# A change to a kernel

A Trainium2 kernel in raw Bass. Each change is traced through the code before it is run; then its result is given, and at the end why.

## The inputs

From the reference program:

~~~python
kernel_name = 'mk_conv_seq_d2_conv_nhwc512_r4_d6e3ec'
~~~

The reference program's inputs, by name, type and shape:

~~~text
x: float32 [8, 32, 32, 128]
L0_conv_ln_scale: float32 [128]
L0_conv_ln_bias: float32 [128]
L0_conv_w_qkv: float32 [128, 384]
L0_conv_b_qkv: float32 [384]
L0_conv_w_out: float32 [128, 128]
L0_conv_b_out: float32 [128]
L1_conv_Win: float32 [128, 128]
L1_conv_b_in: float32 [128]
L1_conv_Wq: float32 [128, 128]
L1_conv_Wk: float32 [128, 128]
L1_conv_Wv: float32 [128, 128]
L1_conv_g1: float32 [128]
L1_conv_be1: float32 [128]
L1_conv_g2: float32 [128]
L1_conv_be2: float32 [128]
L1_conv_Wf1: float32 [128, 256]
L1_conv_bf1: float32 [256]
L1_conv_Wf2: float32 [256, 128]
L1_conv_bf2: float32 [128]
L1_conv_Wout: float32 [128, 128]
L1_conv_bout: float32 [128]
~~~

## The kernel

This version passes the check below. Parts that the changes do not touch are left out, as marked.

~~~python
import concourse.bass as bass
from concourse import mybir
from contextlib import ExitStack
P = 128
IMAGES, SIDE, C = 8, 32, 128
T = SIDE * SIDE
TILES = T // P
HALF = 512
HEADS, HD = 8, 16
PAIRS = HEADS // 2
PARTS = 3
ROWS1 = PARTS * 2 * HD
MROW = PARTS * HD
STEPS = PAIRS * TILES
POOL = 4
GRID = SIDE // POOL
POS = GRID * GRID
TOPK = 16
FF = 2 * C
SCALE = HD ** -0.5
SAFE_SQUARES = 60 / SCALE * 2 / 1.02
LN0_EPS, LN1_EPS = 1e-6, 1e-3
RSQRT_MAGIC = float(0x5F3759DF)
AT_LN0, AT_XN, AT_Q, AT_K, AT_V, AT_TOKX = 2, (8, 10), (11, 12), (13, 14), (15, 16), (18, 19)
AT_BOUND, AT_FLAG = (20, 21, 24, 26), 27
AT_AT, AT_TOK, AT_T, AT_Q1, AT_PK, AT_SC, AT_RT, AT_RB = 2, 4, 7, 7, 9, (11, 12, 13, 14), 15, 16
AT_SEL, AT_S2, AT_E2, AT_PT, AT_TOK2, AT_TT2, AT_T2 = 17, 18, 18, 20, 21, 23, 27
AT_FF, AT_GELU, AT_OUT = (28, 29), 29, (30, 31)
WARM = {AT_TOK: 4, AT_T: 28, AT_PK: 8, AT_SC[0]: 36, AT_SEL: 8, AT_PT: 16, AT_T2: 22, AT_OUT[0]: 8}
WAKE = 24
BEFORE = 15
AFTER = 38
TURNS_0 = PAIRS - 1 + BEFORE
TURNS = PAIRS + BEFORE
KQ_TURN = 6 + sum(TILES * j + 1 <= AT_K[1] for j in range(1, PAIRS))
V_TURN = 8 + sum(TILES * j + 1 <= AT_V[1] for j in range(1, PAIRS))
BEFORE_STEPS = 21
AFTER_STEPS = 45
FIRST_STEPS = 17
def two_layers(nc, x, ln_scale, ln_bias, w_qkv, b_qkv, w_out, b_out, Win, b_in, Wq, Wk, Wv, g1, be1, g2, be2,
               Wf1, bf1, Wf2, bf2, Wout, bout, out):
    fp32, f32r, bf16, i32 = mybir.dt.float32, mybir.dt.float32r, mybir.dt.bfloat16, mybir.dt.int32
    ALU = mybir.AluOpType
    ACT = mybir.ActivationFunctionType
    AX = mybir.AxisListType
# ... lines 46 to 48 left out
    with ExitStack() as ctx:
        def sb(name, shape, dt=fp32):
            return ctx.enter_context(nc.sbuf_tensor(name, shape, dt))
        def sem(name):
            return ctx.enter_context(nc.semaphore(name))
# ... lines 54 to 64 left out
        tok_bias, out_bias = sb("tok_bias", [P, C]), sb("out_bias", [P, C])
        win_sum, all_ones = sb("win_sum", [P, C]), sb("all_ones", [P, P])
        ident = sb("ident", [P, P])
        head_mask = sb("head_mask", [P, HEADS])
        below = sb("below", [POS, POS])
        iota_i, iota_f = sb("iota_i", [POS, TOPK], i32), sb("iota_f", [POS, TOPK])
        ones_row, ones_col = sb("ones_row", [1, POS]), sb("ones_col", [P, 1])
        X, xn = sb("X", [P, TILES, C]), sb("xn", [P, TILES, C])
        xhT, xnT = sb("xhT", [P, T]), sb("xnT", [P, T])
        squares, head_mask_b = sb("squares", [P, 2, T], bf16), sb("head_mask_b", [P, HEADS], bf16)
        peak, above, flag = sb("peak", [HEADS, 8]), sb("above", [P, 1]), sb("flag", [1, 1], i32)
        st0, ln0 = sb("st0", [P, TILES, 6]), sb("ln0", [P, 8, TILES])
        tokx_new, tokx = sb("tokx_new", [P, TILES, C]), sb("tokx", [P, TILES, C])
        qh, ql, kh, kl = (sb(n, [P, T], f32r) for n in ("qh", "ql", "kh", "kl"))
        v_new = sb("v_new", [P, TILES, C])
        Qs = sb("Qs", [P, PAIRS, T], f32r)
        Ks = sb("Ks", [P, PAIRS, T], f32r)
# ... lines 82 to 105 left out
        S = ctx.enter_context(nc.psum_tensor("S", [P, 2, T], fp32))
        O = ctx.enter_context(nc.psum_tensor("O", [P, HALF], fp32))
        A = ctx.enter_context(nc.psum_tensor("A", [P, HALF], fp32))
        BC = [ctx.enter_context(nc.psum_tensor(f"BC{i}", [P, HALF], fp32)) for i in range(2)]
        qkv_in, fold_in, weights_in = sem("qkv_in"), sem("fold_in"), sem("weights_in")
        first_filled = sem("first_filled")
        first_act, first_dve = sem("first_act"), sem("first_dve")
        first_steps = sem("first_steps")
        consts = sem("consts")
        vsetup = sem("vsetup")
# ... lines 116 to 120 left out
        a_filled, a_drained = sem("a_filled"), sem("a_drained")
# ... lines 122 to 124 left out
        before_done = sem("before_done")
        att_done = sem("att_done")
        after_done = sem("after_done")
        squares_first, squares_ready = sem("squares_first"), sem("squares_ready")
# ... lines 129 to 138 left out
        out_done = sem("out_done")
        sp_passed, pool_passed, pe_passed, dve_passed = sem("sp_passed"), sem("pool_passed"), sem("pe_passed"), sem("dve_passed")
        STACK_DMAS = 2 * (2 * PARTS + 1)
        MAX_TILES = HEADS * TILES
        QKV_DMAS, FOLD_DMAS, WEIGHT_DMAS = 6, 8, 10 + PARTS
        STACK1_DMAS = PAIRS * PARTS
        FIRST_FLAG, FIRST_DVE = 11, 13
        FIRST = [A, O, BC[0], BC[1], S[:, 0, 0:HALF], S[:, 0, HALF:T], S[:, 1, 0:HALF], S[:, 1, HALF:T]]
        def next_turn(turns):
            turns[1] += 1
            return turns[0] + turns[1]
        def half(t, h):
            return t[:, h * HALF:(h + 1) * HALF]
        def tiles4(t, h):
            return t[:, 4 * h:4 * h + 4, :]
        def flat4(t, h):
            return tiles4(t, h).rearrange("p a c -> p (a c)")
        def wait_for_flag(eng, base):
            if isinstance(base, int) and base == 0:
                eng.wait_ge(first_dve, FIRST_FLAG)
            else:
                eng.wait_ge(a_drained, base)
        block = ctx.enter_context(nc.Block())
        @block.sync
        def _(sp):
            def load_x(n):
                if not (isinstance(n, int) and n == 0):
                    sp.wait_ge(xn_ready, n)
                src = x_v[n] if isinstance(n, int) else x_v[bass.ds(n, 1)].rearrange("o p t c -> (o p) t c")
                sp.dma_start(X[:, :, :], src).then_inc(x_in, 16)
# ... lines 169 to 186 left out
            def row_maximum(n):
                sp.wait_ge(mneg_ready, n + 1)
                for h in range(HEADS):
                    r = 64 * (h % 2) + MROW
                    sp.dma_start(Qs[r:r + 1, h // 2, :].rearrange("o (t q) -> o t q", t=TILES).bitcast(fp32),
                                 mneg[h * TILES:(h + 1) * TILES, :].bitcast(fp32)).then_inc(mrow_in, 16)
            def stack1(n):
                for part, q in enumerate((q1h, q1h, q1l)):
                    if part == 0:
                        for h in range(2):
                            sp.wait_ge(b_drained[h], n * (AFTER // 2) + 4)
                    if part == 2:
                        sp.wait_ge(q1l_ready, n + 1)
                    for j in range(PAIRS):
                        r = 2 * HD * j
                        sp.dma_start(Q1s[2 * HD * part:2 * HD * (part + 1), j, :].bitcast(fp32), q[r:r + 2 * HD, :].bitcast(fp32))\
                            .then_inc(q1_stacked, 16)
            def store(n):
                dst = out_v[n] if isinstance(n, int) else out_v[bass.ds(n, 1)].rearrange("o p t c -> (o p) t c")
                for h in range(2):
                    sp.wait_ge(b_drained[h], (n + 1) * (AFTER // 2))
                    sp.dma_start(dst[:, 4 * h:4 * h + 4, :], tiles4(Y, h)).then_inc(out_done, 16)
# ... lines 209 to 219 left out
            def key_ones(j):
                for a in range(2):
                    r = 64 * a + MROW
                    sp.dma_start(Ks[r:r + 1, j, :].bitcast(fp32), k_ones[:, :]).then_inc(stack_in[j], 16)
# ... lines 224 to 234 left out
            def image(n, base, first=False, last=False, load=True):
                wait_for_flag(sp, base)
                sp.sem_inc(sp_passed, 1)
                with sp.If(sp.value_load(flag[0:1, 0:1], min_val=0, max_val=HEADS) > 0):
                    row_maximum(n)
                with sp.Else():
                    sp.sem_inc(mrow_in, 16 * HEADS)
                k_turn = base + (0 if first else 1) + KQ_TURN
                if load and not last:
                    load_x(n + 2)
                if not first:
                    stack1(n - 1)
                if not last:
                    for j in range(PAIRS - 1):
                        stack(n + 1, j, a_drained, k_turn - 2, k_turn)
                if not first:
                    store(n - 1)
                if not last:
                    stack(n + 1, PAIRS - 1, a_drained, k_turn - 2, k_turn)
# ... lines 254 to 262 left out
        def _(pool):
            def wait(signal, value):
                pool.wait_ge(signal, value)
                pool.sem_inc(pool_passed, 1)
            def step(n, ins):
                ins.then_inc(consts, 1)
                pool.wait_ge(consts, n)
# ... lines 270 to 284 left out
            def normalise(dst, src, ln, ready, need, done):
                wait(ready, need)
                for t in range(TILES):
                    ins = pool.tensor_scalar(dst[:, t, :], src[:, t, :], ln[:, 0, t:t + 1], ln[:, 1, t:t + 1],
                                             ALU.subtract, ALU.mult)
                ins.then_inc(done, 1)
            def place_v(n, j, v_drained, turns):
                wait(v_drained, turns)
                if not (isinstance(n, int) and n == 0):
                    wait(pv_done, STEPS * (n - 1) + TILES * (j + 1))
                pool.tensor_copy(Va[:, :, 2 * j:2 * j + 2, 0:HD],
                                 v_new[:, :, 2 * HD * j:2 * HD * (j + 1)].rearrange("p t (h d) -> p t h d", h=2))\
                    .then_inc(va_ready, 1)
            def means_share(n):
                wait(fold_added, 3)
                wait(ln0_ready, n + 1)
                if not (isinstance(n, int) and n == 0):
                    wait(tokx_moved, n)
                for t in range(TILES):
                    ins = pool.tensor_scalar(tokx_new[:, t, :], win_sum[:, :], ln0[:, 0, t:t + 1], None, ALU.mult)
                ins.then_inc(means_ready, 1)
            def square(n, k_turn):
                wait(a_drained, k_turn)
                for i, part in enumerate((qh, kh)):
                    ins = pool.tensor_tensor(squares[:, i, :], part[:, :].bitcast(fp32), part[:, :].bitcast(fp32), ALU.mult)
                ins.then_inc(squares_ready, 1)
            def q1_rest(n):
                wait(b_drained[0], n * (AFTER // 2) + 4)
                wait(b_drained[1], n * (AFTER // 2) + 4)
                if not (isinstance(n, int) and n == 0):
                    wait(q1_stacked, 16 * STACK1_DMAS * n)
                pool.tensor_tensor(q1l[:, :], q1T[:, :], q1h[:, :].bitcast(fp32), ALU.subtract).then_inc(q1l_ready, 1)
# ... lines 317 to 319 left out
            def image(n, base, first=False, last=False):
                v_turn = base + (0 if first else 1) + V_TURN
                if not first:
                    place_v(n, PAIRS - 1, a_drained, base)
                    wait(b_drained[1], (n - 1) * (AFTER // 2) + 2)
                if first:
                    wait(first_dve, FIRST_DVE)
                else:
                    wait(a_drained, base)
                pool.tensor_tensor(tokx[:, :, :], tokx_new[:, :, :], tok_bias[:, :].unsqueeze(1).to_broadcast([P, TILES, C]),
                                   ALU.add).then_inc(tokx_moved, 1)
                if not last:
                    normalise(xn, X, ln0, ln0_ready, n + 2, xn_ready)
                if not first:
                    q1_rest(n - 1)
                if not last:
                    square(n + 1, v_turn - V_TURN + KQ_TURN)
                    means_share(n + 1)
                    place_v(n + 1, 0, a_drained, v_turn)
                    place_v(n + 1, 1, a_drained, v_turn)
                    place_v(n + 1, 2, a_drained, v_turn)
# ... lines 341 to 346 left out
        def _(pe):
            def b_turn(n, k):
                b, before = k % 2, n * (AFTER // 2) + k // 2
                if not (isinstance(before, int) and before == 0):
                    pe.wait_ge(b_drained[b], before)
                return BC[b], b_filled[b]
            def b_ready(n, k):
                pe.wait_ge(b_drained[k % 2], n * (AFTER // 2) + k // 2 + 1)
            def a_turn(turns):
                k = next_turn(turns)
                if not (isinstance(k, int) and k == 1):
                    pe.wait_ge(a_drained, k - 1)
            def before_tasks(n, turns, s):
                if s in AT_XN:
                    h = AT_XN.index(s)
                    pe.wait_ge(xn_ready, n + 1)
                    a_turn(turns)
                    for t in range(4):
                        mm = pe.transpose(A[:, t * P:(t + 1) * P], xn[:, 4 * h + t, :], ident[:, :])
                    mm.then_inc(a_filled, 1)
                if s in AT_Q + AT_K:
                    c, h = (0, AT_Q.index(s)) if s in AT_Q else (C, AT_K.index(s))
                    a_turn(turns)
                    pe.matmul(A[:, :], wqkv_s[:, c:c + C], half(xnT, h), start=True, stop=True).then_inc(a_filled, 1)
                if s in AT_V:
                    a_turn(turns)
                    by_token(A, a_filled, [(xnT, wqkv_s[:, 2 * C:3 * C])], AT_V.index(s))
                if s in AT_TOKX:
                    a_turn(turns)
                    by_token(A, a_filled, [(xhT, win_s[:, :])], AT_TOKX.index(s))
                if s in AT_BOUND:
                    i, h = divmod(AT_BOUND.index(s), 2)
                    pe.wait_ge(squares_ready, n)
                    a_turn(turns)
                    pe.matmul(A[0:HEADS, :], head_mask_b[:, :], squares[:, i, h * HALF:(h + 1) * HALF],
                              start=True, stop=True).then_inc(a_filled, 1)
                if s == AT_FLAG:
                    pe.wait_ge(before_done, n * BEFORE_STEPS)
                    a_turn(turns)
                    pe.matmul(A[0:1, 0:1], above[:, :], ones_col[:, :], start=True, stop=True).then_inc(a_filled, 1)
            def row_maxima(n):
                for j in range(PAIRS):
                    pe.wait_ge(stack_in[j], 32 + 16 * STACK_DMAS * (n + 1))
                if not (isinstance(n, int) and n == 0):
                    pe.wait_ge(probs_ready, 2 * STEPS * n)
                for t in range(TILES):
                    for h in range(HEADS):
                        k = t * HEADS + h
                        if not (isinstance(n, int) and n == 0 and k < 2):
                            pe.wait_ge(max_drained, MAX_TILES * n + k - 1)
                        r = 64 * (h % 2)
                        for c in range(2):
                            mm = pe.matmul(S[:, k % 2, c * HALF:(c + 1) * HALF],
                                           Qs[r:r + MROW, h // 2, t * P:(t + 1) * P],
                                           Ks[r:r + MROW, h // 2, c * HALF:(c + 1) * HALF], start=True, stop=True)
                        mm.then_inc(max_filled, 1)
                pe.wait_ge(max_drained, MAX_TILES * (n + 1))
                pe.sem_inc(pe_passed, 1)
                pe.transpose(S[0:MAX_TILES, 0, 0:P], mx[:, :], ident[:, :]).then_inc(max_turned, 1)
                pe.wait_ge(mneg_ready, n + 1)
                pe.wait_ge(mrow_in, 16 * HEADS * (n + 1))
            def scores(n, s, c):
                j, kb = s // TILES, s % TILES
                before = 2 * STEPS * n + 2 * s + c - 1
                if not (isinstance(before, int) and before <= 0):
                    pe.wait_ge(probs_ready, before)
                if kb == 0 and c == 0:
                    pe.wait_ge(stack_in[j], 32 + 16 * STACK_DMAS * (n + 1))
                for a in range(2):
                    head = slice(64 * a, 64 * a + MROW + 1)
                    mm = pe.matmul(S[:, c, a * HALF:(a + 1) * HALF], Ks[head, j, kb * P:(kb + 1) * P],
                                   Qs[head, j, c * HALF:(c + 1) * HALF], start=True, stop=True)
                mm.then_inc(scores_ready, 1)
            def weighted(n, s):
                j, kb = s // TILES, s % TILES
# ... lines 422 to 426 left out
                for a in range(2):
                    for c in range(2):
                        r = 32 * (2 * a + c)
                        mm = pe.matmul(O[r:r + 32, :], Va[:, kb, 2 * j + a, :], Pr[:, s % 2, c, a * HALF:(a + 1) * HALF],
                                       start=(kb == 0), stop=(kb == TILES - 1))
                mm.then_inc(pv_done, 1)
            def turn_o(n, j, turns):
                pe.wait_ge(o_copied, PAIRS * n + j + 1)
                a_turn(turns)
                for t in range(4):
                    mm = pe.transpose(A[:, t * P:(t + 1) * P], Ot[:, t * P:(t + 1) * P], ident[:, :])
                mm.then_inc(a_filled, 1)
            def turn4(bank, filled, src, h):
                for t in range(4):
                    mm = pe.transpose(bank[:, t * P:(t + 1) * P], src[:, 4 * h + t, :], ident[:, :])
                mm.then_inc(filled, 1)
            def by_token(bank, filled, pairs, h):
                for t in range(4):
                    c = (4 * h + t) * P
                    for i, (lhs, w) in enumerate(pairs):
                        mm = pe.matmul(bank[:, t * P:(t + 1) * P], lhs[:, c:c + P], w, start=(i == 0),
                                       stop=(i == len(pairs) - 1))
                mm.then_inc(filled, 1)
            def after_tasks(n, s, attn_turn):
# ... lines 451 to 524 left out
                if s in AT_FF:
                    f = AT_FF.index(s)
                    for h in range(2):
                        b_ready(n, 30 + h)
                        bank, filled = b_turn(n, 32 + 2 * f + h)
                        pe.matmul(bank[:, :], wf1_s[:, f * C:(f + 1) * C], half(tT, h), start=True, stop=True)\
                            .then_inc(filled, 1)
                if s == AT_GELU:
                    for h in range(2):
# ... lines 534 to 538 left out
                if s in AT_OUT:
                    h = AT_OUT.index(s)
                    for f in range(2):
                        pe.wait_ge(gelu_ready, 2 * n + 1 + f)
                        for t in range(4):
                            c = (4 * h + t) * P
                            mm = pe.matmul(BC[h][:, t * P:(t + 1) * P], hT[:, f, c:c + P], w2o[:, f, :],
                                           start=False, stop=(t == 3 and f == 1))
                    mm.then_inc(b_filled[h], 1)
            def by_token_first(bank, lhs, w, h):
                by_token(bank, first_filled, [(lhs, w)], h)
# ... lines 550 to 556 left out
            for i in range(4):
                if i < 2:
                    pe.wait_ge(first_act, 1 + i)
                pe.matmul(FIRST[4 + i], wqkv_s[:, i // 2 * C:(i // 2 + 1) * C], half(xnT, i % 2), start=True, stop=True)\
                    .then_inc(first_filled, 1)
            pe.wait_ge(fold_in, 16 * FOLD_DMAS)
            pe.transpose(BC[0][:, 0:P], wo_s[:, :], ident[:, :])
            pe.transpose(BC[0][:, P:2 * P], wf2_s[:, 0, :], ident[:, :])
            pe.transpose(BC[0][:, 2 * P:3 * P], wf2_s[:, 1, :], ident[:, :]).then_inc(folded, 1)
            for h in range(2):
                by_token_first(FIRST[h], xnT, wqkv_s[:, 2 * C:3 * C], h)
# ... lines 568 to 570 left out
            pe.matmul(BC[1][:, 2 * C:3 * C], wT[:, 2, :], wout_s[:, :], start=True, stop=True).then_inc(folded, 1)
            pe.matmul(BC[0][:, 0:C], vecB[:, 0, :], win_s[:, :], start=True, stop=True)
            pe.matmul(BC[0][:, C:2 * C], vecB[:, 1, :], wout_s[:, :], start=True, stop=True)
            pe.wait_ge(vsetup, 1)
            pe.matmul(BC[0][:, 2 * C:3 * C], all_ones[:, :], win_s[:, :], start=True, stop=True).then_inc(folded, 1)
            pe.wait_ge(vsetup, 2)
            for i in range(4):
                pe.wait_ge(squares_first, 1 + i // 2)
                pe.matmul(FIRST[4 + i][0:HEADS, :], head_mask_b[:, :], squares[:, i // 2, i % 2 * HALF:(i % 2 + 1) * HALF],
                          start=True, stop=True).then_inc(first_filled, 1)
            pe.wait_ge(first_dve, 10)
            pe.wait_ge(first_steps, FIRST_STEPS)
            pe.matmul(FIRST[4][0:1, 0:1], above[:, :], ones_col[:, :], start=True, stop=True).then_inc(first_filled, 1)
            pe.wait_ge(fold_added, 3)
            pe.wait_ge(fold_copied, 3)
            for h in range(2):
                by_token_first(BC[h], xhT, win_s[:, :], h)
            def image(n, base, first=False, last=False):
                wait_for_flag(pe, base)
                pe.sem_inc(pe_passed, 1)
                with pe.If(pe.value_load(flag[0:1, 0:1], min_val=0, max_val=HEADS) > 0):
                    row_maxima(n)
                with pe.Else():
                    pe.sem_inc(max_filled, MAX_TILES)
                    pe.sem_inc(max_turned, 1)
                turns = [base, 0]
                for s in range(STEPS):
                    scores(n, s, 0)
                    scores(n, s, 1)
                    if s > 0:
                        weighted(n, s - 1)
                    elif not first:
                        weighted(n - 1, STEPS - 1)
                    if s == 1 and not first:
                        turn_o(n - 1, PAIRS - 1, turns)
                    if s > 1 and s % TILES == 1:
                        turn_o(n, s // TILES - 1, turns)
                    if not last:
                        before_tasks(n + 1, turns, s)
                    if not first:
                        after_tasks(n - 1, s, base + 1)
            image(0, 0, first=True)
            pe.wait_ge(weights_in, 16 * WEIGHT_DMAS)
            pe.wait_ge(first_dve, FIRST_DVE)
            with pe.Fori(1, IMAGES - 1) as n:
                image(n, TURNS_0 + (n - 1) * TURNS)
# ... lines 617 to 627 left out
        def _(act):
            def drain_a(turns):
                k = next_turn(turns)
                act.wait_ge(a_filled, k)
            def drain_b(n, k):
                act.wait_ge(b_filled[k % 2], n * (AFTER // 2) + k // 2 + 1)
                return BC[k % 2], b_drained[k % 2]
            def exps(n, s, c):
                act.wait_ge(scores_ready, 2 * STEPS * n + 2 * s + c + 1)
                used = STEPS * n + s - 1
                if c == 0 and not (isinstance(used, int) and used <= 0):
                    act.wait_ge(pv_done, used)
                act.activation(Pr[:, s % 2, c, :], S[:, c, :], ACT.Exp, scale=SCALE).then_inc(probs_ready, 1)
            def before_tasks(n, turns, s):
                if s in AT_XN:
                    h = AT_XN.index(s)
                    drain_a(turns)
                    act.activation(half(xhT, h), A[:, :], ACT.Copy)
                    act.activation(half(xnT, h), A[:, :], ACT.Identity, bias=LNB, scale=LNS).then_inc(a_drained, 1)
                for _ in range((AT_Q + AT_K + AT_V + AT_TOKX + AT_BOUND + (AT_FLAG,)).count(s)):
                    next_turn(turns)
            def after_tasks(n, s):
                if s in (AT_T, AT_T2):
                    g, be, k0 = (G1, BE1, 4) if s == AT_T else (G2, BE2, 30)
                    for h in range(2):
                        bank, drained = drain_b(n, k0 + h)
                        act.activation(half(tT, h), bank[:, :], ACT.Identity, bias=be, scale=g).then_inc(drained, 1)
                if s == AT_Q1:
                    if not (isinstance(n, int) and n == 0):
                        act.wait_ge(q1_stacked, 16 * STACK1_DMAS * n)
                    for h in range(2):
                        bank, drained = drain_b(n, 6 + h)
                        act.activation(half(q1T, h), bank[:, :], ACT.Copy)
                        act.activation(half(q1h, h), bank[:, :], ACT.Copy).then_inc(drained, 1)
                if s in (AT_PT, AT_TT2):
                    dst, k0 = {AT_PT: (E2T, 24), AT_TT2: (tok2T, 28)}[s]
                    for h in range(2):
                        bank, drained = drain_b(n, k0 + h)
                        act.activation(half(dst, h), bank[:, :], ACT.Copy).then_inc(drained, 1)
                if s == AT_S2:
                    for h in range(2):
                        act.wait_ge(b_drained[h], n * (AFTER // 2) + 12)
                        g = slice(TILES * HEADS // 2 * h, TILES * HEADS // 2 * (h + 1))
                        act.activation(E2[:, g, :], E2[:, g, :], ACT.Exp, scale=SCALE).then_inc(e2_exp, 1)
                if s == AT_GELU:
                    for f in range(2):
                        for h in range(2):
                            act.wait_ge(b_drained[h], n * (AFTER // 2) + 17 + f)
                        act.activation(hT[:, f, :], hT[:, f, :], ACT.Gelu).then_inc(gelu_ready, 1)
            act.wait_ge(fold_in, 16 * FOLD_DMAS)
            act.wait_ge(consts, 2)
            act.activation(vecB[:, 0, :], ident[:, :], ACT.Identity, bias=BO, scale=0.0)
            act.activation(vecB[:, 1, :], ident[:, :], ACT.Identity, bias=BF2, scale=0.0).then_inc(fold_copied, 1)
            act.wait_ge(qkv_in, 16 * QKV_DMAS)
            for h in range(2):
                act.wait_ge(first_filled, 1 + h)
                act.activation(half(xnT, h), FIRST[6 + h][:, :], ACT.Identity, bias=LNB, scale=LNS)
                act.activation(half(xhT, h), FIRST[6 + h][:, :], ACT.Copy).then_inc(first_act, 1)
            for i in range(4):
                act.wait_ge(first_filled, 3 + i)
                act.activation(half(kh if i >= 2 else qh, i % 2), FIRST[4 + i][:, :], ACT.Identity, bias=BK if i >= 2 else BQ)\
                    .then_inc(first_hi, 1)
            act.wait_ge(folded, 1)
            act.activation(wT[:, :, :].rearrange("p a c -> p (a c)"), BC[0][:, 0:3 * P], ACT.Copy).then_inc(fold_copied, 1)
            for i, part in enumerate((qh, kh)):
# ... lines 693 to 696 left out
                act.wait_ge(first_hi, 2 + 2 * i)
                act.wait_ge(first_dve, 2 + 2 * i)
                act.activation(squares[:, i, :], part[:, :].bitcast(fp32), ACT.Square).then_inc(squares_first, 1)
            def image(n, base, first=False, last=False):
                turns = [base, 0]
                for s in range(STEPS):
                    exps(n, s, 0)
                    exps(n, s, 1)
                    if (s == 1 and not first) or (s > 1 and s % TILES == 1):
                        next_turn(turns)
                    if not last:
                        before_tasks(n + 1, turns, s)
                    if not first:
                        after_tasks(n - 1, s)
# ... lines 711 to 718 left out
        def _(dve):
            def step(own, ins):
                ins.then_inc(own[0], 1)
                own[2] += 1
                dve.wait_ge(own[0], own[1] + own[2])
            def drain_a(turns):
                dve.wait_ge(a_filled, next_turn(turns))
            def drain_b(n, k):
                dve.wait_ge(b_filled[k % 2], n * (AFTER // 2) + k // 2 + 1)
                return BC[k % 2], b_drained[k % 2]
# ... lines 729 to 753 left out
            def drain_tokx(bank, h):
                for i in range(4):
                    t = 4 * h + i
                    ins = dve.scalar_tensor_tensor(out=tokx_new[:, t, :], in0=bank[:, i * C:(i + 1) * C],
                                                   scalar=ln0[:, 6, t:t + 1], in1=tokx_new[:, t, :], op0=ALU.mult, op1=ALU.add)
                return ins
            def drain_qk(own, bank, is_k, h):
                hi, lo, bias = (kh, kl, BK) if is_k else (qh, ql, BQ)
                step(own, dve.tensor_scalar(half(hi, h), bank, bias, None, ALU.add))
                return dve.scalar_tensor_tensor(out=half(lo, h), in0=bank, scalar=bias, in1=half(hi, h).bitcast(fp32),
                                                op0=ALU.add, op1=ALU.subtract)
            def drain_v(bank, h):
                return dve.tensor_tensor(tiles4(v_new, h), bank[:, :].rearrange("p (t c) -> p t c", t=4),
                                         rows[:, 0:1, :].to_broadcast([P, 4, C]), ALU.add)
            def bound(own):
                step(own, dve.tensor_reduce(peak[:, 4:6], peak[:, 0:4].rearrange("h (i c) -> h i c", i=2), AX.X, ALU.max))
                step(own, dve.tensor_tensor(peak[:, 6:7], peak[:, 4:5], peak[:, 5:6], ALU.add))
                step(own, dve.tensor_scalar(above[0:HEADS, :], peak[:, 6:7], SAFE_SQUARES, None, ALU.is_gt))
            def before_tasks(n, turns, own, s):
                if s in AT_XN:
                    next_turn(turns)
                if s == AT_LN0:
                    dve.wait_ge(x_in, 16 * (n + 1))
                    layer_norm(own, X, st0, ln0, LN0_EPS, ln0_ready, deviation=True)
                if s in AT_Q + AT_K:
                    h = AT_Q.index(s) if s in AT_Q else AT_K.index(s)
                    if s == AT_Q[0]:
                        for j in range(PAIRS):
                            dve.wait_ge(stack_in[j], 32 + 16 * STACK_DMAS * n)
                    drain_a(turns)
                    drain_qk(own, A[:, :], s in AT_K, h).then_inc(a_drained, 1)
                if s in AT_V:
                    dve.wait_ge(va_ready, PAIRS * n)
                    drain_a(turns)
                    drain_v(A, AT_V.index(s)).then_inc(a_drained, 1)
                if s in AT_TOKX:
                    h = AT_TOKX.index(s)
                    dve.wait_ge(means_ready, n + 1)
                    drain_a(turns)
                    drain_tokx(A, h).then_inc(a_drained, 1)
                if s in AT_BOUND:
                    i = AT_BOUND.index(s)
                    drain_a(turns)
                    dve.tensor_reduce(peak[:, i:i + 1], A[0:HEADS, :], AX.X, ALU.max).then_inc(a_drained, 1)
                if s == AT_BOUND[3]:
                    dve.wait_ge(a_drained, turns[0] + turns[1])
                    bound(own)
                if s == AT_FLAG:
                    dve.wait_ge(mrow_in, 16 * HEADS * n)
                    drain_a(turns)
                    dve.tensor_copy(flag[:, :], A[0:1, 0:1]).then_inc(a_drained, 1)
            def row_maxima(n):
                for t in range(TILES):
                    for h in range(HEADS):
                        k = t * HEADS + h
                        dve.wait_ge(max_filled, MAX_TILES * n + k + 1)
                        dve.tensor_reduce(mx[:, h * TILES + t:h * TILES + t + 1], S[:, k % 2, :], AX.X, ALU.max)\
                            .then_inc(max_drained, 1)
                dve.wait_ge(max_turned, n + 1)
                dve.tensor_scalar(mneg[:, :], S[0:MAX_TILES, 0, 0:P], -1.0, None, ALU.mult).then_inc(mneg_ready, 1)
            def copy_o(n, j):
                dve.wait_ge(pv_done, STEPS * n + TILES * (j + 1))
                dve.tensor_copy(Ot[:, :], O[:, :]).then_inc(o_copied, 1)
            def divide_o(n, j, turns, own):
                drain_a(turns)
                o = A[:, :].rearrange("p (t a c e) -> p t a c e", t=4, a=2, c=2)
                r = rden[:, :].rearrange("p (t a c) -> p t a c", t=4, a=2)
                step(own, dve.reciprocal(rden[:, :].rearrange("p (u o) -> p u o", o=1),
                                        A[:, :].rearrange("p (u e) -> p u e", e=32)[:, :, HD:HD + 1]))
                for c in range(2):
                    ins = dve.tensor_tensor(
                        attn[:, 4 * c:4 * c + 4, 2 * HD * j:2 * HD * (j + 1)].rearrange("p t (a d) -> p t a d", a=2),
                        o[:, :, :, c, 0:HD], r[:, :, :, c:c + 1].to_broadcast([P, 4, 2, HD]), ALU.mult)
                ins.then_inc(a_drained, 1)
            def normal_form(own, src):
                layer_norm(own, src, st1, ln1, LN1_EPS, after_done)
                own[2] += 1
                dve.wait_ge(own[0], own[1] + own[2])
                for t in range(TILES):
                    ins = dve.tensor_scalar(that[:, t, :], src[:, t, :], ln1[:, 0, t:t + 1], ln1[:, 1, t:t + 1],
                                            ALU.subtract, ALU.mult)
                    if t % 4 == 3:
                        ins.then_inc(that_ready, 1)
            def after_tasks(n, own, s):
# ... lines 838 to 841 left out
                if s == AT_TOK:
                    dve.wait_ge(tokx_moved, n + 1)
                    for h in range(2):
                        bank, drained = drain_b(n, 2 + h)
                        dve.tensor_tensor(flat4(tok, h), bank[:, :], flat4(tokx, h), ALU.add).then_inc(drained, 1)
                        dve.wait_ge(drained, n * (AFTER // 2) + 2)
                    normal_form(own, tok)
                if s == AT_T:
                    for h in range(2):
                        dve.wait_ge(b_drained[h], n * (AFTER // 2) + 3)
                        fields = pooled[:, POS // 2 * h:POS // 2 * (h + 1)]
                        step(own, dve.tensor_reduce(fields.rearrange("p (y x) -> p y x", x=GRID),
                                                    half(tT, h).rearrange("p (y a x b) -> p y x a b", y=GRID // 2, a=POOL, x=GRID),
                                                    AX.XY, ALU.add))
                        dve.tensor_scalar(fields, fields, 1.0 / POOL ** 2, None, ALU.mult).then_inc(pooled_ready, 1)
                if s == AT_PK:
                    bank, drained = drain_b(n, 8)
                    keys = bank[0:ROWS1, 0:PAIRS * POS].rearrange("p (j k) -> p j k", j=PAIRS)
                    def place(rows1, part):
                        for a in range(2):
                            ins = dve.tensor_scalar(K1s[rows1, :, a, :], part[rows1, :, :].bitcast(fp32),
                                                    pair_mask[rows1, a:a + 1], None, ALU.mult)
                        return ins
# ... lines 865 to 887 left out
                if s == AT_RB:
                    bank, drained = drain_b(n, 19)
                    dve.tensor_copy(rB[:, :], bank[0:POS, 0:POS]).then_inc(drained, 1)
                    dve.wait_ge(drained, n * (AFTER // 2) + 10)
                    step(own, dve.tensor_tensor(rsel[:, :], rB[:, :], ident[0:POS, 0:POS], ALU.mult))
# ... lines 893 to 898 left out
                    dve.tensor_scalar(hot[:, :, :], iota_f[:, :].unsqueeze(1).to_broadcast([POS, HEADS, TOPK]),
                                      rank[:, 0:1], None, ALU.is_equal).then_inc(hot_ready, 1)
                if s == AT_SEL:
                    mask = head_mask[:, :].unsqueeze(2)
# ... lines 903 to 908 left out
                G = TILES * HEADS // 2
# ... lines 910 to 925 left out
                if s == AT_TOK2:
                    for h in range(2):
                        bank, drained = drain_b(n, 26 + h)
                        dve.tensor_tensor(flat4(tok2, h), bank[:, :], flat4(tok, h), ALU.add).then_inc(drained, 1)
                        dve.wait_ge(drained, n * (AFTER // 2) + 14)
                    normal_form(own, tok2)
# ... lines 932 to 937 left out
                if s in AT_OUT:
                    h = AT_OUT.index(s)
                    if h == 0 and not (isinstance(n, int) and n == 0):
                        dve.wait_ge(out_done, 2 * 16 * n)
                    bank, drained = drain_b(n, 36 + h)
                    dve.tensor_tensor(tiles4(Y, h), bank[:, :].rearrange("p (t c) -> p t c", t=4),
                                      out_bias[:, :].unsqueeze(1).to_broadcast([P, 4, C]), ALU.add).then_inc(drained, 1)
            dve.memset(all_ones[:, :], 1.0)
            dve.memset(ones_row[:, :], 1.0)
            dve.memset(ones_col[:, :], 1.0)
            dve.memset(above[:, :], 0.0)
            dve.memset(no_maximum, 0.0)
            dve.memset(k_ones[:, :], 1.0).then_inc(vsetup, 1)
            dve.wait_ge(consts, 11)
            dve.tensor_copy(head_mask_b[:, :], head_mask[:, :])
            dve.tensor_copy(iota_f[:, :], iota_i[:, :]).then_inc(vsetup, 1)
            own = [first_steps, 0, 0]
            dve.wait_ge(x_in, 16)
            layer_norm(own, X, st0, ln0, LN0_EPS, ln0_ready, deviation=True)
            dve.wait_ge(ln0_ready, 1)
            for t in range(TILES):
# ... lines 959 to 963 left out
            for i in range(4):
                hi, lo, bias = (kh, kl, BK) if i >= 2 else (qh, ql, BQ)
                dve.wait_ge(first_filled, 3 + i)
                dve.wait_ge(first_hi, 1 + i)
                dve.scalar_tensor_tensor(out=half(lo, i % 2), in0=FIRST[4 + i], scalar=bias, in1=half(hi, i % 2).bitcast(fp32),
                                         op0=ALU.add, op1=ALU.subtract).then_inc(first_dve, 1)
            for h in range(2):
                dve.wait_ge(first_filled, 7 + h)
                drain_v(FIRST[h], h).then_inc(first_dve, 1)
            dve.wait_ge(fold_in, 16 * FOLD_DMAS)
            dve.wait_ge(folded, 3)
            dve.tensor_tensor(tok_bias[:, :], BC[0][:, 0:C], rows[:, 1, :], ALU.add).then_inc(fold_added, 1)
            dve.tensor_tensor(out_bias[:, :], BC[0][:, C:2 * C], rows[:, 2, :], ALU.add).then_inc(fold_added, 1)
            dve.tensor_copy(win_sum[:, :], BC[0][:, 2 * C:3 * C]).then_inc(fold_added, 1)
            for i in range(4):
                dve.wait_ge(first_filled, 9 + i)
                dve.tensor_reduce(peak[:, i:i + 1], FIRST[4 + i][0:HEADS, :], AX.X, ALU.max).then_inc(first_dve, 1)
            dve.wait_ge(first_dve, 10)
            bound(own)
            assert own[2] == FIRST_STEPS
            dve.wait_ge(first_filled, 13)
            dve.tensor_copy(flag[:, :], FIRST[4][0:1, 0:1]).then_inc(first_dve, 1)
            dve.wait_ge(means_ready, 1)
            for h in range(2):
                dve.wait_ge(first_filled, 14 + h)
                drain_tokx(BC[h], h).then_inc(first_dve, 1)
            def image(n, base, first=False, last=False):
                wait_for_flag(dve, base)
                dve.sem_inc(dve_passed, 1)
                with dve.If(dve.value_load(flag[0:1, 0:1], min_val=0, max_val=HEADS) > 0):
                    row_maxima(n)
                with dve.Else():
                    dve.sem_inc(max_drained, MAX_TILES)
                    dve.sem_inc(mneg_ready, 1)
                turns = [base, 0]
                own_b = [before_done, n * BEFORE_STEPS, 0]
                own_a = [after_done, (n - 1) * AFTER_STEPS if not first else 0, 0]
                own_o = [att_done, n * PAIRS - (0 if first else 1), 0]
                for s in range(STEPS):
                    if s == 0 and not first:
                        copy_o(n - 1, PAIRS - 1)
                    if s > 0 and s % TILES == 0:
                        copy_o(n, s // TILES - 1)
                    if s == 1 and not first:
                        divide_o(n - 1, PAIRS - 1, turns, own_o)
                    if s > 1 and s % TILES == 1:
                        divide_o(n, s // TILES - 1, turns, own_o)
                    if not last:
                        before_tasks(n + 1, turns, own_b, s)
                    if not first:
                        after_tasks(n - 1, own_a, s)
                assert last or own_b[2] == BEFORE_STEPS
                assert first or own_a[2] == AFTER_STEPS
# ... lines 1017 to 1027 left out
_INS = ['x', 'L0_conv_ln_scale', 'L0_conv_ln_bias', 'L0_conv_w_qkv', 'L0_conv_b_qkv', 'L0_conv_w_out', 'L0_conv_b_out',
# ... lines 1029 to 1031 left out
_OUTS = [((8, 32, 32, 128), 'float32')]
def kernel(**inputs):
# ... lines 1034 to 1039 left out
    for name in _INS:
        a = _np.ascontiguousarray(inputs[name])
        arrays[f"in_{name}_dram"] = a
        args.append(nc.dram_tensor(f"in_{name}_dram", a.shape, _mybir.dt.from_np(a.dtype), kind="ExternalInput").ap())
    for i, (shape, dtype) in enumerate(_OUTS):
        dt = _mybir.dt.from_np(_np.dtype(dtype))
        args.append(nc.dram_tensor(f"out_{i}_dram", shape, dt, kind="ExternalOutput").ap())
# ... lines 1047 to 1051 left out
~~~

## The check

Each version is built for the chip and then run in the instruction-level simulator with its race detector on. The run must end, and the outputs must be finite and agree with the reference within bounds. A version can fail by a data race, a semaphore race, a deadlock, NaN or inf, wrong values, a read of memory that it has not written, or a refusal by the build. The simulator fills memory that was never written with NaN and refuses most reads of bytes that still belong to an earlier tile.

## Change 1, to the kernel above

~~~diff
--- before.py
+++ after.py
@@ -22,21 +22,21 @@
 LN0_EPS, LN1_EPS = 1e-6, 1e-3
 RSQRT_MAGIC = float(0x5F3759DF)
 AT_LN0, AT_XN, AT_Q, AT_K, AT_V, AT_TOKX = 2, (8, 10), (11, 12), (13, 14), (15, 16), (18, 19)
-AT_BOUND, AT_FLAG = (20, 21, 24, 26), 27
+AT_BOUND, AT_FLAG = 20, 22
 AT_AT, AT_TOK, AT_T, AT_Q1, AT_PK, AT_SC, AT_RT, AT_RB = 2, 4, 7, 7, 9, (11, 12, 13, 14), 15, 16
 AT_SEL, AT_S2, AT_E2, AT_PT, AT_TOK2, AT_TT2, AT_T2 = 17, 18, 18, 20, 21, 23, 27
 AT_FF, AT_GELU, AT_OUT = (28, 29), 29, (30, 31)
 WARM = {AT_TOK: 4, AT_T: 28, AT_PK: 8, AT_SC[0]: 36, AT_SEL: 8, AT_PT: 16, AT_T2: 22, AT_OUT[0]: 8}
 WAKE = 24
-BEFORE = 15
+BEFORE = 12
 AFTER = 38
 TURNS_0 = PAIRS - 1 + BEFORE
 TURNS = PAIRS + BEFORE
 KQ_TURN = 6 + sum(TILES * j + 1 <= AT_K[1] for j in range(1, PAIRS))
 V_TURN = 8 + sum(TILES * j + 1 <= AT_V[1] for j in range(1, PAIRS))
-BEFORE_STEPS = 21
+BEFORE_STEPS = 22
 AFTER_STEPS = 45
-FIRST_STEPS = 17
+FIRST_STEPS = 18
 def two_layers(nc, x, ln_scale, ln_bias, w_qkv, b_qkv, w_out, b_out, Win, b_in, Wq, Wk, Wv, g1, be1, g2, be2,
                Wf1, bf1, Wf2, bf2, Wout, bout, out):
     fp32, f32r, bf16, i32 = mybir.dt.float32, mybir.dt.float32r, mybir.dt.bfloat16, mybir.dt.int32
@@ -68,11 +68,11 @@
         head_mask = sb("head_mask", [P, HEADS])
         below = sb("below", [POS, POS])
         iota_i, iota_f = sb("iota_i", [POS, TOPK], i32), sb("iota_f", [POS, TOPK])
-        ones_row, ones_col = sb("ones_row", [1, POS]), sb("ones_col", [P, 1])
+        ones_row = sb("ones_row", [1, POS])
         X, xn = sb("X", [P, TILES, C]), sb("xn", [P, TILES, C])
         xhT, xnT = sb("xhT", [P, T]), sb("xnT", [P, T])
-        squares, head_mask_b = sb("squares", [P, 2, T], bf16), sb("head_mask_b", [P, HEADS], bf16)
-        peak, above, flag = sb("peak", [HEADS, 8]), sb("above", [P, 1]), sb("flag", [1, 1], i32)
+        squares, head_mask_b = sb("squares", [P, 2, T], bf16), sb("head_mask_b", [P, 32], bf16)
+        peak, prow, flag = sb("peak", [P, 1]), sb("prow", [1, 256]), sb("flag", [1, 1], i32)
         st0, ln0 = sb("st0", [P, TILES, 6]), sb("ln0", [P, 8, TILES])
         tokx_new, tokx = sb("tokx_new", [P, TILES, C]), sb("tokx", [P, TILES, C])
         qh, ql, kh, kl = (sb(n, [P, T], f32r) for n in ("qh", "ql", "kh", "kl"))
@@ -142,7 +142,7 @@
         MAX_TILES = HEADS * TILES
         QKV_DMAS, FOLD_DMAS, WEIGHT_DMAS = 6, 8, 10 + PARTS
         STACK1_DMAS = PAIRS * PARTS
-        FIRST_FLAG, FIRST_DVE = 11, 13
+        FIRST_FLAG, FIRST_DVE = 8, 10
         FIRST = [A, O, BC[0], BC[1], S[:, 0, 0:HALF], S[:, 0, HALF:T], S[:, 1, 0:HALF], S[:, 1, HALF:T]]
         def next_turn(turns):
             turns[1] += 1
@@ -356,6 +356,13 @@
                 k = next_turn(turns)
                 if not (isinstance(k, int) and k == 1):
                     pe.wait_ge(a_drained, k - 1)
+            def sums_of_squares(bank, filled):
+                for i in range(2):
+                    for h in range(2):
+                        r = 32 * (2 * i + h)
+                        mm = pe.matmul(bank[r:r + 32, :], head_mask_b[:, :], squares[:, i, h * HALF:(h + 1) * HALF],
+                                       start=True, stop=True)
+                mm.then_inc(filled, 1)
             def before_tasks(n, turns, s):
                 if s in AT_XN:
                     h = AT_XN.index(s)
@@ -374,16 +381,13 @@
                 if s in AT_TOKX:
                     a_turn(turns)
                     by_token(A, a_filled, [(xhT, win_s[:, :])], AT_TOKX.index(s))
-                if s in AT_BOUND:
-                    i, h = divmod(AT_BOUND.index(s), 2)
+                if s == AT_BOUND:
                     pe.wait_ge(squares_ready, n)
                     a_turn(turns)
-                    pe.matmul(A[0:HEADS, :], head_mask_b[:, :], squares[:, i, h * HALF:(h + 1) * HALF],
-                              start=True, stop=True).then_inc(a_filled, 1)
+                    sums_of_squares(A, a_filled)
                 if s == AT_FLAG:
-                    pe.wait_ge(before_done, n * BEFORE_STEPS)
                     a_turn(turns)
-                    pe.matmul(A[0:1, 0:1], above[:, :], ones_col[:, :], start=True, stop=True).then_inc(a_filled, 1)
+                    pe.transpose(A[0:1, 0:P], peak[:, :], ident[:, :]).then_inc(a_filled, 1)
             def row_maxima(n):
                 for j in range(PAIRS):
                     pe.wait_ge(stack_in[j], 32 + 16 * STACK_DMAS * (n + 1))
@@ -574,13 +578,10 @@
             pe.wait_ge(vsetup, 1)
             pe.matmul(BC[0][:, 2 * C:3 * C], all_ones[:, :], win_s[:, :], start=True, stop=True).then_inc(folded, 1)
             pe.wait_ge(vsetup, 2)
-            for i in range(4):
-                pe.wait_ge(squares_first, 1 + i // 2)
-                pe.matmul(FIRST[4 + i][0:HEADS, :], head_mask_b[:, :], squares[:, i // 2, i % 2 * HALF:(i % 2 + 1) * HALF],
-                          start=True, stop=True).then_inc(first_filled, 1)
-            pe.wait_ge(first_dve, 10)
-            pe.wait_ge(first_steps, FIRST_STEPS)
-            pe.matmul(FIRST[4][0:1, 0:1], above[:, :], ones_col[:, :], start=True, stop=True).then_inc(first_filled, 1)
+            pe.wait_ge(squares_first, 2)
+            sums_of_squares(FIRST[4], first_filled)
+            pe.wait_ge(first_dve, 7)
+            pe.transpose(FIRST[5][0:1, 0:P], peak[:, :], ident[:, :]).then_inc(first_filled, 1)
             pe.wait_ge(fold_added, 3)
             pe.wait_ge(fold_copied, 3)
             for h in range(2):
@@ -644,7 +645,7 @@
                     drain_a(turns)
                     act.activation(half(xhT, h), A[:, :], ACT.Copy)
                     act.activation(half(xnT, h), A[:, :], ACT.Identity, bias=LNB, scale=LNS).then_inc(a_drained, 1)
-                for _ in range((AT_Q + AT_K + AT_V + AT_TOKX + AT_BOUND + (AT_FLAG,)).count(s)):
+                for _ in range((AT_Q + AT_K + AT_V + AT_TOKX + (AT_BOUND, AT_FLAG)).count(s)):
                     next_turn(turns)
             def after_tasks(n, s):
                 if s in (AT_T, AT_T2):
@@ -765,10 +766,14 @@
             def drain_v(bank, h):
                 return dve.tensor_tensor(tiles4(v_new, h), bank[:, :].rearrange("p (t c) -> p t c", t=4),
                                          rows[:, 0:1, :].to_broadcast([P, 4, C]), ALU.add)
-            def bound(own):
-                step(own, dve.tensor_reduce(peak[:, 4:6], peak[:, 0:4].rearrange("h (i c) -> h i c", i=2), AX.X, ALU.max))
-                step(own, dve.tensor_tensor(peak[:, 6:7], peak[:, 4:5], peak[:, 5:6], ALU.add))
-                step(own, dve.tensor_scalar(above[0:HEADS, :], peak[:, 6:7], SAFE_SQUARES, None, ALU.is_gt))
+            def bound(own, row):
+                both = prow[:, 0:P].rearrange("o (i h e) -> o i h e", i=2, h=2)
+                larger = prow[:, P:P + 64].rearrange("o (i e) -> o i e", i=2)
+                step(own, dve.tensor_copy(prow[:, 0:P], row))
+                step(own, dve.tensor_tensor(larger, both[:, :, 0, :], both[:, :, 1, :], ALU.max))
+                step(own, dve.tensor_tensor(prow[:, 192:224], prow[:, P:P + 32], prow[:, P + 32:P + 64], ALU.add))
+                step(own, dve.tensor_reduce(prow[:, 224:225], prow[:, 192:224], AX.X, ALU.max))
+                return dve.tensor_scalar(flag[:, :], prow[:, 224:225], SAFE_SQUARES, None, ALU.is_gt)
             def before_tasks(n, turns, own, s):
                 if s in AT_XN:
                     next_turn(turns)
@@ -791,17 +796,13 @@
                     dve.wait_ge(means_ready, n + 1)
                     drain_a(turns)
                     drain_tokx(A, h).then_inc(a_drained, 1)
-                if s in AT_BOUND:
-                    i = AT_BOUND.index(s)
+                if s == AT_BOUND:
                     drain_a(turns)
-                    dve.tensor_reduce(peak[:, i:i + 1], A[0:HEADS, :], AX.X, ALU.max).then_inc(a_drained, 1)
-                if s == AT_BOUND[3]:
-                    dve.wait_ge(a_drained, turns[0] + turns[1])
-                    bound(own)
+                    dve.tensor_reduce(peak[:, :], A[:, :], AX.X, ALU.max).then_inc(a_drained, 1)
                 if s == AT_FLAG:
                     dve.wait_ge(mrow_in, 16 * HEADS * n)
                     drain_a(turns)
-                    dve.tensor_copy(flag[:, :], A[0:1, 0:1]).then_inc(a_drained, 1)
+                    bound(own, A[0:1, 0:P]).then_inc(a_drained, 1)
             def row_maxima(n):
                 for t in range(TILES):
                     for h in range(HEADS):
@@ -944,12 +945,11 @@
                                       out_bias[:, :].unsqueeze(1).to_broadcast([P, 4, C]), ALU.add).then_inc(drained, 1)
             dve.memset(all_ones[:, :], 1.0)
             dve.memset(ones_row[:, :], 1.0)
-            dve.memset(ones_col[:, :], 1.0)
-            dve.memset(above[:, :], 0.0)
+            dve.memset(head_mask_b[:, :], 0.0)
             dve.memset(no_maximum, 0.0)
             dve.memset(k_ones[:, :], 1.0).then_inc(vsetup, 1)
             dve.wait_ge(consts, 11)
-            dve.tensor_copy(head_mask_b[:, :], head_mask[:, :])
+            dve.tensor_copy(head_mask_b[:, 0:HEADS], head_mask[:, :])
             dve.tensor_copy(iota_f[:, :], iota_i[:, :]).then_inc(vsetup, 1)
             own = [first_steps, 0, 0]
             dve.wait_ge(x_in, 16)
@@ -975,17 +975,14 @@
             dve.tensor_tensor(tok_bias[:, :], BC[0][:, 0:C], rows[:, 1, :], ALU.add).then_inc(fold_added, 1)
             dve.tensor_tensor(out_bias[:, :], BC[0][:, C:2 * C], rows[:, 2, :], ALU.add).then_inc(fold_added, 1)
             dve.tensor_copy(win_sum[:, :], BC[0][:, 2 * C:3 * C]).then_inc(fold_added, 1)
-            for i in range(4):
-                dve.wait_ge(first_filled, 9 + i)
-                dve.tensor_reduce(peak[:, i:i + 1], FIRST[4 + i][0:HEADS, :], AX.X, ALU.max).then_inc(first_dve, 1)
-            dve.wait_ge(first_dve, 10)
-            bound(own)
+            dve.wait_ge(first_filled, 9)
+            dve.tensor_reduce(peak[:, :], FIRST[4], AX.X, ALU.max).then_inc(first_dve, 1)
+            dve.wait_ge(first_filled, 10)
+            bound(own, FIRST[5][0:1, 0:P]).then_inc(first_dve, 1)
             assert own[2] == FIRST_STEPS
-            dve.wait_ge(first_filled, 13)
-            dve.tensor_copy(flag[:, :], FIRST[4][0:1, 0:1]).then_inc(first_dve, 1)
             dve.wait_ge(means_ready, 1)
             for h in range(2):
-                dve.wait_ge(first_filled, 14 + h)
+                dve.wait_ge(first_filled, 11 + h)
                 drain_tokx(BC[h], h).then_inc(first_dve, 1)
             def image(n, base, first=False, last=False):
                 wait_for_flag(dve, base)
~~~

### Trace

1. The hunks in order:
- Constants: `AT_BOUND, AT_FLAG = 20, 22`, `BEFORE = 12`, `BEFORE_STEPS = 22`, `FIRST_STEPS = 18`.
- SBUF: `ones_col` and `above` go, `head_mask_b` becomes [P, 32] bf16, `peak` becomes [P, 1], and `prow` [1, 256] is new.
- `FIRST_FLAG, FIRST_DVE = 8, 10`.
- PE: `sums_of_squares` does four matmuls into four quadrants of one bank. The flag turn transposes `peak` and no longer waits on `before_done`.
- PE preamble: `squares_first` 2, sums into FIRST[4], `first_dve` 7, transpose into FIRST[5]. The `first_steps` wait goes.
- ACT: the turn count tuple changes.
- DVE: `bound(own, row)` works on `prow` and writes `flag`. BOUND and FLAG have one drain each.
- DVE setup: `head_mask_b` is zeroed, then columns 0:8 are copied.
- DVE preamble: `first_filled` waits become 9, 10 and 11 + h.

2. Turns of bank A. Before tasks per image: XN 2, Q 2, K 2, V 2, TOKX 2, BOUND 1, FLAG 1, which is 12 = `BEFORE`. TURNS_0 = 3 + 12 = 15 and TURNS = 16. PE and DVE each take one turn at s = 20 and one at s = 22. ACT's tuple `(AT_BOUND, AT_FLAG)` counts one at each. XN is ACT's own drain, and DVE skips it with `next_turn`. `turn_o` falls at s = 9, 17, 25, plus s = 1 when not first. In image 0 the turns run XN 1 (s=8), turn_o 2 (s=9), XN 3 (s=10), Q 4-5, K 6-7, V 8-9, turn_o 10, TOKX 11-12, BOUND 13, FLAG 14, turn_o 15. Base 15 for image 1 agrees. `KQ_TURN` = 6 + 1 = 7 is the second K turn, and `V_TURN` = 8 + 1 = 9 is the second V turn. Neither moves.

3. Private step counts. The old `BEFORE_STEPS` 21 = layer norm + 4 (Q, K) + 3, so the norm counts 14. New: 14 + 4 + 4 = 22. `bound` has four `step` calls (copy, max, add, reduce), and its last instruction is returned. `FIRST_STEPS` = 14 + 4 = 18. Both asserts hold. `layer_norm` is left out, but the old sum fixes its count.

4. `first_dve`: four lo parts make 4, two v parts 6, the peak reduce 7, the flag 8, two tokx 10. This agrees with PE's wait for 7 and with FIRST_FLAG 8 and FIRST_DVE 10. `first_filled`: XN 1-2, q/k 3-6, v 7-8, sums 9, transpose 10, tokx 11-12. DVE waits 9, 10, 11 + h. No cycle: DVE's reduce waits for 9, PE's transpose waits for 7 on `first_dve`, DVE's `bound` waits for 10. `fold_added` 3 is incremented by DVE before the reduce.

5. Does FIRST[4] still have a reader when `sums_of_squares` overwrites it? FIRST[4..7] are read by ACT (`first_hi`) and DVE (`first_dve` 1..4). ACT raises `squares_first` to 2 only after `act.wait_ge(first_hi, 4)` and `act.wait_ge(first_dve, 4)`. PE waits for 2. FIRST[5] had its last reader counted in `first_dve` 2, and PE waits for 7. The DVE reduce reads S's first bank; the transpose writes the next bank. Image 0's scores write S only after `first_dve` 8, whose instruction follows the waited copy of FIRST[5]. Closed.

6. Four matmuls into one bank. Output rows are `bank[r:r + 32, :]` with r = 0, 32, 64, 96, stationary [128, 32], moving [128, 512], all K = 128. Each `start=True` clears the bank only on the quadrants it writes, as the Trainium skill's PSUM page has it, so no group damages another. They are column tiles of one row span, so the row-tile collision does not arise. One increment on the last serves, since the TensorE page states matmuls complete in program order. All 128 rows × 512 columns are written, so the reduce over `A[:, :]` reads nothing unwritten. Rows 8..31 of each quadrant are sums with a zero mask, hence 0.

7. Transpose of `peak`: [128, 1] with `ident` [128, 128] gives [1, 128], fp32 in and out, one row in `A[0:1, 0:P]`. Is `peak` complete? The a_turn of FLAG (14 in image 0) waits `a_drained` 13, which is the reduce's own increment. The dropped `before_done` wait protected `above`, which no longer exists. The next write to `peak` comes an image later, after DVE has waited for the `a_filled` of the transpose. Closed.

8. `bound` arithmetic. Element 32·(2i + h) + e matches `(i h e)`. The max over h gives 2 × 32 at 128..191; the add of 128:160 and 160:192 goes to 192:224; the reduce goes to 224. Every shape matches: [1, 2, 32] three times, then [1, 32]. The old form added max q and max k per head, compared, and counted heads. The new one compares the largest sum, so it is positive in exactly the same cases. Padding zeros cannot exceed nonnegative sums. `flag` gets 0 or 1, inside min 0 and max 8. Each read of `prow` follows a waited `step`. The last read of element 224 carries `first_dve` or `a_drained`, both waited before the next image's steps. Only one PSUM input exists, in the copy. `prow` 225:256 is never read.

9. `flag` is now written at s = 22 rather than 27. Could an engine still load the old one? SP increments `mrow_in` after its load, and DVE waits `16 * HEADS * n`. PE's load precedes the matmul whose `a_filled` DVE waits for. DVE loads on its own queue before. Image n + 1 waits for `a_drained` at base, which lies past turn 14. Closed.

10. Does s = 22 introduce a cycle? PE's FLAG turn needs only DVE's reduce at s = 20, which precedes DVE's TOK2 at 21. DVE's FLAG needs PE's transpose at s = 22. PE's next A turn is s = 25, which needs DVE's FLAG, ahead of `copy_o` at 24. The order is monotone. `squares_ready` is waited at s = 20 as before. `weighted` and parts of `after_tasks` are left out; nothing printed there uses the changed turns.

11. `head_mask_b`. DVE issues `dve.memset(head_mask_b[:, :], 0.0)`, two more memsets, `dve.wait_ge(consts, 11)`, then `dve.tensor_copy(head_mask_b[:, 0:HEADS], head_mask[:, :])`. These are two writes to columns 0:8 on one engine, with no printed semaphore from the first to the second; `consts` is Pool's. Is this a race? The VectorE page says the next op does not start until the pipe empties, but warns that this drain is no data-visibility fence for a same-engine read after write. Here the copy reads `head_mask`, not the zeros, so that measured hazard is absent. ScalarE/VectorE queues are strict FIFO, and two memsets plus Pool's constants lie between. Final bytes are mask then zeros. PE reads only after `vsetup` 2, carried by the later `iota_f` copy. For a write after write on one engine the Trainium skill does not say outright that it needs a semaphore. This point stays partly open.

12. Removed names: no printed line still uses `ones_col` or `above`. SBUF grows by about 1 KiB; the total cannot be formed from what is printed.

13. Weighing: counts, turns, banks, values and lifetimes all agree. The riskiest new access is the copy over the fresh memset of `head_mask_b`, a same-queue write after write. It rests on in-order DVE execution, and its readers are closed by `pe.wait_ge(vsetup, 2)`. If anything fails, a race report there would be first. The forecast is a pass.

Verdict before the run: it passes the check (chance of passing: 72 in 100).

### Result

The version failed with a data race.

~~~text
RaceCondition: Single-core race (core 0)
WRITE(head_mask_b) without proper synchronization with prior op WRITE(head_mask_b) which is DVE instruction #3, but this WRITE is only synchronized with DVE instructions through #0.
Prior Instruction I-6122 : DVE Memset out=[dt.uint32@head_mask_b_set:[[16, 128], [1, 16]]] mode=Const constant=0 
Current Instruction I-6126 : DVE TensorCopy wait:S[consts]>=11 out=[dt.bfloat16@head_mask_b_set:[[32, 128], [1, 8]]] in=[dt.float32@head_mask_set:[[8, 128], [1, 8]]] 
~~~

## Trying a fix

Step 11 named this pair: DVE #3 is the added `head_mask_b` memset, I-6126 the copy into `head_mask_b[:, 0:HEADS]`. The copy's `consts` >= 11 counts Pool's work, hence "through #0". A wait on DVE's own `vsetup`, already raised by `k_ones`'s later memset, must precede the copy.

~~~diff
--- before.py
+++ after.py
@@ -950,4 +950,5 @@
             dve.memset(k_ones[:, :], 1.0).then_inc(vsetup, 1)
             dve.wait_ge(consts, 11)
+            dve.wait_ge(vsetup, 1)
             dve.tensor_copy(head_mask_b[:, 0:HEADS], head_mask[:, :])
             dve.tensor_copy(iota_f[:, :], iota_i[:, :]).then_inc(vsetup, 1)
~~~

The `k_ones` memset follows the `head_mask_b` memset in DVE's in-order queue, so its completion covers it, and the copy then starts behind `vsetup` 1. The second `vsetup` increment is ordered after the new wait, so no count changes and no cycle appears. The waited `step` calls order the `prow` accesses within `bound`, and turn waits, with DVE's `mrow_in` wait for `flag`, cover `peak` and `flag`. What remains is a fault in the new transpose or in left-out lines that the early stop hid. Chance of passing: 88 in 100.

The patched version passed the check.

The run confirms that the `vsetup` wait closes the reported race and that no second fault was hidden behind it; the patched version was not run on a chip. The wait cures the fault and keeps the whole change. It gives up the copy's freedom to start before the `k_ones` memset has completed. Zeroing only `head_mask_b[:, HEADS:32]` would be another place to mend, since the two writes would then be disjoint; no run tested it.

## Why change 1 failed

The rule that decides the case comes from the race message: a second write to the same bytes on DVE needs a wait or an explicit drain that covers the first. Before the change there was no such pair, because the copy was the only printed write to `head_mask_b`.

Whether a chip would be harmed is unclear. The VectorE page's measured hazard is a stale same-engine read, removed by one intervening DVE op; this pair is two writes with two memsets between.

The trace in hindsight. Step 11 went wrong. It found the exact pair, noted "no printed semaphore from the first to the second; `consts` is Pool's", and then let FIFO order and the two memsets between stand in for a wait. The printed code hinted at the stricter practice: `step` follows each dependent DVE instruction with `dve.wait_ge(own[0], own[1] + own[2])`, even between neighbours on the same queue.

Step 13 then ranked that open point as the likeliest failure yet forecast a pass.

Step 8 holds: `bound`'s last instruction reads `prow` element 224 and carries `first_dve` or `a_drained`, and the earlier reads of `prow` each carry a `step` wait. The turn, step and semaphore counts of steps 2 to 4 recount correctly, and the patched version passed with them unchanged.

To carry over. When a change puts a memset, or any other write, in front of an existing write to the same bytes on DVE, find a wait or an explicit drain that covers the first write. A wait on another engine's increments that are not themselves ordered after that write, or DVE's queue order with instructions between, does not satisfy the race detector.
